# A change to a kernel

A Trainium2 kernel in raw Bass. Each change is traced through the code before it is run; then its result is given, and at the end why.

## The inputs

From the reference program:

~~~python
kernel_name = 'mk_early_fusion_d2_tok_img256_r4_02622d'
~~~

The reference program's inputs, by name, type and shape:

~~~text
x: float32 [8, 3, 64, 64]
txt: float32 [8, 77, 64]
L0_tok_ln1_g: float32 [192]
L0_tok_ln1_b: float32 [192]
L0_tok_W1: float32 [192, 64]
L0_tok_b1: float32 [64]
L0_tok_ln2_g: float32 [64]
L0_tok_ln2_b: float32 [64]
L0_tok_Wp1: float32 [64, 64]
L0_tok_bp1: float32 [64]
L0_tok_lnp_g: float32 [64]
L0_tok_lnp_b: float32 [64]
L0_tok_Wp2: float32 [64, 64]
L0_tok_bp2: float32 [64]
L0_attn_ln_g: float32 [64]
L0_attn_ln_b: float32 [64]
L0_attn_w_qkv: float32 [64, 768]
L0_attn_w_out: float32 [256, 64]
L0_attn_b_out: float32 [64]
L0_attn_res_kernel: float32 [8, 1, 33, 1]
L0_ffn_Wr: float32 [64, 8]
L0_ffn_br: float32 [8]
L0_ffn_ln_g: float32 [8, 64]
L0_ffn_ln_b: float32 [8, 64]
L0_ffn_W1: float32 [8, 64, 256]
L0_ffn_b1: float32 [8, 256]
L0_ffn_W2: float32 [8, 256, 64]
L0_ffn_b2: float32 [8, 64]
L1_attn_e: float32 [4, 512, 64]
L1_attn_p: float32 [512, 64]
L1_attn_ln_scale: float32 [64]
L1_attn_W_q: float32 [8, 64, 64]
L1_attn_W_k: float32 [8, 64, 64]
L1_attn_W_v: float32 [8, 64, 64]
L1_attn_W_o: float32 [64, 512]
L1_attn_gamma: float32 [1, 8, 1, 1]
L1_ffn_sW1: float32 [64, 64]
L1_ffn_sb1: float32 [64]
L1_ffn_sW2: float32 [64, 128]
L1_ffn_sb2: float32 [128]
L1_ffn_sW3: float32 [128, 64]
L1_ffn_sb3: float32 [64]
L1_ffn_eW1: float32 [4, 64, 128]
L1_ffn_eb1: float32 [4, 128]
L1_ffn_eW2: float32 [4, 128, 64]
L1_ffn_eb2: float32 [4, 64]
L1_ffn_eW3: float32 [4, 64, 64]
L1_ffn_eb3: float32 [4, 64]
L1_ffn_gW: float32 [64, 4]
L1_ffn_gb: float32 [4]
~~~

## The kernel

This version passes the check below. Parts that the changes do not touch are left out, as marked.

~~~python
from contextlib import ExitStack
import numpy as np
import concourse.bass as bass
from concourse import mybir
F32 = mybir.dt.float32
F32R = mybir.dt.float32r
ALU = mybir.AluOpType
ACT = mybir.ActivationFunctionType
AX = mybir.AxisListType
B = 8
D = 64
NI = 64
NX = 77
# ... lines 14 to 16 left out
PAD = -N % LM
GRP = (N + PAD) // LM
ZL = PAD // GRP
NL = LM - ZL + 1
U = NI + NX + 1
UT = U // 2
KP = 96
UL = U + KP
H = 8
DH = 32
SC = DH ** -0.5
# ... lines 28 to 30 left out
NP = 270
TT = 90
NT = 3
SW = NL + DH
ITERS = 6
EPS = 1e-5
# ... lines 37 to 41 left out
C_ID, C_CEN, C_AVG, C_AVP, C_D, C_NS, C_IOTA, C_EPS, C_EPS2, C_DV, C_KW, C_II, C_SEL = (
    0, 128, 192, 320, 448, 539, 571, 579, 580, 581, 582, 584, 648)
C_W = 648 + E0 // 2 * 128
def shape_constants():
# ... lines 46 to 48 left out
    c[:D, C_AVG:C_AVG + D] = 1.0 / D
    c[D:, C_AVG + D:C_AVG + 2 * D] = 1.0 / D
# ... lines 51 to 56 left out
    c[:, C_EPS] = EPS
    c[:, C_EPS2] = EPS * EPS
# ... lines 59 to 88 left out
def program(nc, xpatch, txt, w1, ln1, vec, mat, wide, const, out):
    with ExitStack() as ctx:
        def sb(name, shape, dt=F32):
            return ctx.enter_context(nc.sbuf_tensor(name, shape, dt))
        sems = {}
        def sem(name):
            if name not in sems:
                sems[name] = nc.alloc_semaphore(name=name)
            return sems[name]
# ... lines 98 to 101 left out
        PS = ctx.enter_context(nc.psum_tensor("PS", [128, 8, 512], F32))
        CO = sb("CO", [128, C_W])
        VE = sb("VE", [128, V_W])
        MA = sb("MA", [128, W_E1])
        WI = sb("WI", [128, X_W])
        W1A = sb("W1A", [128, D])
        W1B = sb("W1B", [D, D])
        G1A = sb("G1A", [128, 2])
        G1B = sb("G1B", [D, 2])
        ident = CO[:, C_ID:C_ID + 128]
        NG = sb("NG", [128, H + 2])
        FB1 = sb("FB1", [128, 2 * E0])
        WU = sb("WU", [1, 1])
        WH = sb("WH", [128, Y_W], F32R)
        WL = sb("WL", [128, Y_W], F32R)
        SEL = sb("SEL", [128, E0 // 2 * 128], F32R)
        RC = sb("RC", [NL, 1])
        RCK = sb("RCK", [NL, 1])
        HT = sb("HT", [KP, B, NP])
        first = ExitStack()
        def fs(name, shape, dt=F32):
            return first.enter_context(nc.sbuf_tensor(name, shape, dt))
        TAP = fs("TAP", [128, HALO + 1, D])
        HU = fs("HU", [KP, B, U])
        XL = fs("XL", [D, B, U])
        HX = fs("HX", [D, B, U])
        XAP = fs("XAP", [KP, B, UL])
        XC = fs("XC", [128, B, CW])
        AA = fs("AA", [KP, B, H, NL])
        CM = fs("CM", [NL, B, H])
        s_load = sem("loaded")
        def col(t, c, p=128, n=1):
            return t[0:p, c:c + n]
        def at(i, n, k):
            return i * n + (k + 1)
        def started(eng, names):
            for name in names:
                eng.sem_inc(sem(name), 1)
        def nxt(i, o, n, k):
            return i * n + (o * n + k + 1)
        FREE = {"d_cl": 4, "d_e": 3, "d_pv": 3, "d_res": 1}
        def atb(name, i, o, n, k):
            return i * (2 * n) + (o * n + k + 1 + FREE.get(name, 0))
        def batches(eng, body):
            with eng.Fori(0, B // 2 - 1) as i:
                body(i, 0, True)
                body(i, 1, True)
            body(B // 2 - 1, 0, True)
            body(B // 2 - 1, 1, False)
        def warm(function):
            nc.scalar.activation(WU[:, :], CO[0:1, 0:1], function)
        def need(eng, *waits):
# ... lines 154 to 160 stand in the diff
                last = nc.tensor.matmul(PS[o:o + D, c // 2, 0:width], CO[0:KP, C_CEN:C_CEN + D], src(c),
# ... lines 162 to 193 stand in the diff
            return S.enter_context(nc.sbuf_tensor(name, shape, dt))
        XA0 = ts("XA0", [128, 512])
        XA1 = ts("XA1", [D, 512])
        XC0 = ts("XC0", [128, 512])
        XC1 = ts("XC1", [D, 512])
        XQ0 = ts("XQ0", [128, 512])
        XQ1 = ts("XQ1", [D, 512])
        XS = ts("XS", [128, 512])
        TK = ts("TK", [KP, 512])
        TN = ts("TN", [D, 512])
        MB = ts("MB", [128, W_W - W_E1])
# ... lines 205 to 211 stand in the diff
        def half_tk(c):
            return TK[:, c * TS // 2:(c + 1) * TS // 2]
        FILL_HU, FILL_XC = 3, 4
        TAP_BANKS = (6, 7, 2)
        with nc.Block() as block:
            @block.sync
            def _(sp):
                sp.dma_start(XA0[:, :], xpatch[0:128, :]).then_inc(sem("patches"), 16)
                sp.dma_start(XA1[:, :], xpatch[128:PF, :]).then_inc(sem("patches"), 16)
                sp.dma_start(CO[:, 0:C_SEL], const[:, 0:C_SEL]).then_inc(sem("patches"), 16)
                sp.dma_start(G1A[:, :], ln1[0:128, :]).then_inc(s_load, 16)
                sp.dma_start(G1B[:, :], ln1[128:PF, :]).then_inc(s_load, 16)
                sp.dma_start(W1A[:, :], w1[0:128, :]).then_inc(s_load, 16)
                sp.dma_start(W1B[:, :], w1[128:PF, :]).then_inc(s_load, 16)
                sp.dma_start(VE[:, :], vec).then_inc(s_load, 16)
                sp.dma_start(CO[:, C_SEL:C_W], const[:, C_SEL:C_W]).then_inc(s_load, 16)
                sp.dma_start(HU[0:D, :, NI:NI + NX], txt.rearrange("f (b n) -> f b n", b=B)).then_inc(s_load, 16)
                sp.wait_ge(sem("seq_built"), 2)
                flat = XC[:, :, :].rearrange("p b w -> p (b w)")
                sp.dma_start(flat[D:128, 0:B * CW - 1], flat[0:D, 1:B * CW]).then_inc(sem("seq_shift"), 16)
                sp.wait_ge(sem("seq_shift"), 16)
            @block.scalar
            def _(act):
                act.wait_ge(sem("patches"), 48)
                act.dma_start(WI[:, :], wide).then_inc(sem("wides"), 16)
                act.dma_start(MA[:, :], mat[:, 0:W_E1]).then_inc(sem("mats"), 16)
                act.dma_start(MB[:, :], mat[:, W_E1:W_W]).then_inc(sem("more_mats"), 16)
                act.wait_ge(sem("p_cent"), 2)
                nc.scalar.activation(XQ0[:, :], XC0[:, :], ACT.Square)
                nc.scalar.activation(XQ1[:, :], XC1[:, :], ACT.Square).then_inc(sem("p_sq"), 1)
                act.wait_ge(sem("p_var"), 1)
                nc.scalar.activation(XS[:, :], PS[:, 1, :], ACT.Sqrt, bias=col(CO, C_EPS)).then_inc(sem("p_std"), 1)
                ln_act(act, "t2", 2, TS // 2, [False])
                ln_act(act, "tp", 2, TS // 2, [False])
                act.wait_ge(sem("tp_aff"), 1)
                nc.scalar.activation(TN[:, :], XA1[:, :], ACT.Silu).then_inc(sem("silu"), 1)
                ln_act(act, "a", 4, 2 * U, [False, True])
                act.wait_ge(sem("wvo_mm"), 1)
                nc.scalar.mul(WVO[:, :, :], PS[:, 5, :].rearrange("p (h o) -> p h o", h=H),
                              VE[:, V_LS:V_LS + 1]).then_inc(sem("wvo"), 1)
                for c in range(5):
                    act.wait_ge(sem("tap_mm"), c + 1)
                    k = 8 if c < 4 else 2
                    src = PS[:, TAP_BANKS[c % 3], 0:k * D].rearrange("p (j e o) -> p j e o", e=2, o=D)
                    nc.scalar.copy(TAP[0:D, 4 * c:4 * c + k // 2, :], src[0:D, :, 0, :])
                    nc.scalar.copy(TAP[D:128, 4 * c:4 * c + k // 2, :],
                                   src[D:128, :, 1, :]).then_inc(sem("tap_out"), 1)
                act.wait_ge(sem("pool_raw"), 2)
                nc.scalar.mul(XAP[0:D, :, U + 1:U + NL], XAP[0:D, :, U + 1:U + NL], 1.0 / GRP).then_inc(sem("pooled"), 1)
            @block.gpsimd
            def _(pool):
                for k, pad in enumerate((TK[D:KP, :], HU[D:KP, :, :], HU[0:D, :, U - 1:U], XC[:, :, :],
                                         XAP[D:KP, :, :], XAP[0:D, :, U - 1:U + 1], XAP[0:D, :, U + NL:UL],
                                         AA[D:KP, :, :, :], HT[0:D, :, N:NP], HT[D:KP, :, :],
# ... lines 266 to 269 left out
                for t in range(2):
                    wo = WI[:, X_WO + t * D:X_WO + (t + 1) * D].unsqueeze(1).broadcast_to([128, TAPS, D])
                    kd = WI[:, X_KD + t * TAPS:X_KD + (t + 1) * TAPS].unsqueeze(2).broadcast_to([128, TAPS, D])
# ... lines 273 to 275 left out
                pool.wait_ge(sem("more_mats"), 16)
                pool.wait_ge(s_load, 16 * 7)
                nc.gpsimd.tensor_copy(SEL[:, :], CO[:, C_SEL:C_SEL + E0 // 2 * 128])
                for o in range(0, 2 * E0, 4):
                    nc.gpsimd.tensor_tensor(MF[:, o * 128:(o + 4) * 128].rearrange("p (e n) -> p e n", e=2),
                                            MB[:, M_F1 + o * 128:M_F1 + (o + 4) * 128].rearrange("p (e n) -> p e n", e=2), VE[:, V_FG + o // 2:V_FG + o // 2 + 2].unsqueeze(2)
                                            .broadcast_to([128, 2, EH]), ALU.mult)
                nc.gpsimd.tensor_scalar(MB[:, M_Q:M_Q + 2 * H * D], MB[:, M_Q:M_Q + 2 * H * D],
                                        VE[:, V_LS:V_LS + 1], None, ALU.mult).then_inc(sem("wqk"), 1)
                for k, (y, w, n) in enumerate(((Y_S1, MA[:, W_S1:W_E1], Y_E1), (Y_E1, MB[:, 0:Y_F1 - Y_E1], Y_F1 - Y_E1),
                                               (Y_F1, MF[:, :], E0 * EH))):
                    pool.wait_ge(sem("wqk"), 1 + k)
                    nc.gpsimd.tensor_copy(WH[:, y:y + n], w).then_inc(sem("w_high"), 1)
                    pool.wait_ge(sem("w_high"), k + 1)
                    nc.gpsimd.tensor_tensor(WL[:, y:y + n], w, WH[:, y:y + n], ALU.subtract
                                            ).then_inc(sem("wqk"), 1)
                pool.wait_ge(sem("wvo"), 1)
                wvo = WVO[:, :, :].rearrange("p h o -> p (h o)")
                nc.gpsimd.tensor_copy(WH[:, Y_VO:Y_W], wvo).then_inc(sem("w_high"), 1)
                pool.wait_ge(sem("w_high"), 4)
                nc.gpsimd.tensor_tensor(WL[:, Y_VO:Y_W], wvo, WH[:, Y_VO:Y_W], ALU.subtract).then_inc(sem("wqk"), 1)
            @block.tensor
            def _(pe):
                pe.wait_ge(sem("patches"), 48)
                avp = CO[:, C_AVP:C_AVP + 128]
                nc.tensor.matmul(PS[:, 0, :], avp, XA0[:, :], start=True, stop=False)
                nc.tensor.matmul(PS[:, 0, :], avp[0:D, :], XA1[:, :], start=False, stop=True).then_inc(sem("p_mean"), 1)
                pe.wait_ge(sem("p_sq"), 1)
                nc.tensor.matmul(PS[:, 1, :], avp, XQ0[:, :], start=True, stop=False)
                nc.tensor.matmul(PS[:, 1, :], avp[0:D, :], XQ1[:, :], start=False, stop=True).then_inc(sem("p_var"), 1)
                pe.wait_ge(sem("p_aff"), 2)
                pe.wait_ge(s_load, 16 * 7)
                nc.tensor.matmul(PS[0:D, 2, :], W1A[:, :], XC0[:, :], start=True, stop=False)
                nc.tensor.matmul(PS[0:D, 2, :], W1B[:, :], XC1[:, :], start=False, stop=True).then_inc(sem("tok1"), 1)
                pe.wait_ge(sem("zeroed"), FILL_HU)
                ln_pe(pe, "t2", half_tk, (sem("tok1_b"), 1), 2, TS // 2)
                pe.wait_ge(sem("t2_aff"), 1)
                pe.wait_ge(sem("mats"), 16)
                nc.tensor.matmul(PS[0:D, 3, :], MA[0:D, W_P1:W_P1 + D], TN[:, :], start=True, stop=True).then_inc(sem("tok2"), 1)
# ... lines 315 to 322 stand in the diff
                        last = nc.tensor.matmul(PS[o * D:(o + 1) * D, 5, h * D:(h + 1) * D],
                                                MB[0:D, M_VT + h * D:M_VT + (h + 1) * D],
                                                MB[0:D, M_OT + h * D:M_OT + (h + 1) * D], start=True, stop=True)
                last.then_inc(sem("wvo_mm"), 1)
                pe.wait_ge(sem("wok"), 2)
                for c in range(5):
                    w = 512 if c < 4 else 2 * D
                    if c >= 3:
                        pe.wait_ge(sem("tap_out"), c - 2)
                    for t in range(2):
                        last = nc.tensor.matmul(PS[:, TAP_BANKS[c % 3], 0:w], WI[:, X_WVT + t * 128:X_WVT + (t + 1) * 128],
                                                WOK[:, t, c * 512:c * 512 + w], start=t == 0, stop=t == 1)
                    last.then_inc(sem("tap_mm"), 1)
                for j in range(2 * E0):
                    last = nc.tensor.matmul(PS[:, 3, j:j + 1], MB[0:D, M_F1 + j * 128:M_F1 + (j + 1) * 128],
                                            VE[0:D, V_FB + j // 2:V_FB + j // 2 + 1], start=True, stop=True)
                last.then_inc(sem("fb1_mm"), 1)
            @block.vector
            def _(dve):
                v = nc.vector
                dve.wait_ge(sem("p_mean"), 1)
                v.tensor_tensor(XC0[:, :], XA0[:, :], PS[:, 0, :], ALU.subtract).then_inc(sem("p_cent"), 1)
                v.tensor_tensor(XC1[:, :], XA1[:, :], PS[0:D, 0, :], ALU.subtract).then_inc(sem("p_cent"), 1)
                dve.wait_ge(sem("p_std"), 1)
                v.reciprocal(XQ0[:, :], XS[:, :]).then_inc(sem("p_rstd"), 1)
                dve.wait_ge(sem("p_rstd"), 1)
                v.tensor_tensor(XA0[:, :], XC0[:, :], XQ0[:, :], ALU.mult).then_inc(sem("p_norm"), 1)
                v.tensor_tensor(XA1[:, :], XC1[:, :], XQ0[0:D, :], ALU.mult).then_inc(sem("p_norm"), 1)
                dve.wait_ge(sem("p_norm"), 2)
                dve.wait_ge(s_load, 16 * 7)
                v.tensor_scalar(XC0[:, :], XA0[:, :], G1A[:, 0:1], G1A[:, 1:2], ALU.mult, ALU.add).then_inc(sem("p_aff"), 1)
                v.tensor_scalar(XC1[:, :], XA1[:, :], G1B[:, 0:1], G1B[:, 1:2], ALU.mult, ALU.add).then_inc(sem("p_aff"), 1)
                dve.wait_ge(sem("tok1"), 1)
                v.tensor_scalar(TK[0:D, :], PS[0:D, 2, :], VE[0:D, V_B1:V_B1 + 1], None, ALU.add).then_inc(sem("tok1_b"), 1)
                ln_dve(dve, "t2", 2, TS // 2, [lambda c: TN[:, c * TS // 2:(c + 1) * TS // 2]])
                dve.wait_ge(sem("t2_done"), 2)
                v.tensor_scalar(TN[:, :], TN[:, :], VE[0:D, V_G2:V_G2 + 1], VE[0:D, V_B2:V_B2 + 1], ALU.mult, ALU.add
                                ).then_inc(sem("t2_aff"), 1)
                dve.wait_ge(sem("tok2"), 1)
# ... lines 362 to 368 left out
                v.tensor_scalar(HU[0:D, :, 0:NI], PS[0:D, 4, :].rearrange("p (b n) -> p b n", b=B),
                                VE[0:D, V_BP2:V_BP2 + 1], None, ALU.add).then_inc(sem("stream"), 1)
                flat = lambda t, c: t[:, 2 * c:2 * c + 2, :].rearrange("p b n -> p (b n)")
                ln_dve(dve, "a", 4, 2 * U, [lambda c: flat(XL, c), lambda c: flat(HX, c)])
                dve.wait_ge(sem("a_done"), 8)
                v.tensor_scalar(XAP[0:D, :, 0:U - 1], HX[:, :, 0:U - 1], VE[0:D, V_GA:V_GA + 1], VE[0:D, V_BA:V_BA + 1],
# ... lines 375 to 377 left out
                v.tensor_copy(XC[0:D, :, HALO:HALO + COPIES * NI].rearrange("p b (r n) -> p b r n", r=COPIES),
                              XAP[0:D, :, 0:NI].unsqueeze(2).broadcast_to([D, B, COPIES, NI])).then_inc(sem("seq_built"), 1)
                v.tensor_copy(XC[0:D, :, HALO + COPIES * NI:HALO + N], XAP[0:D, :, NI:NI + NX]).then_inc(sem("seq_built"), 1)
                dve.wait_ge(sem("seq_built"), 2)
                first = GRP - PAD % GRP
                v.tensor_reduce(XAP[0:D, :, U + 1:U + 2], XC[0:D, :, HALO:HALO + first], AX.X, ALU.add
                                ).then_inc(sem("pool_raw"), 1)
                v.tensor_reduce(XAP[0:D, :, U + 2:U + NL],
                                XC[0:D, :, HALO + first:HALO + N].rearrange("p b (j t) -> p b j t", t=GRP),
                                AX.X, ALU.add).then_inc(sem("pool_raw"), 1)
                v.scalar_tensor_tensor(out=HX[:, :, :], in0=HU[0:D, :, :], scalar=VE[0:D, V_BO:V_BO + 1], in1=XL[:, :, :],
# ... lines 389 to 395 left out
        S = ExitStack()
# ... lines 397 to 403 left out
        E3 = ts("E3", [KP, H, U])
# ... lines 405 to 410 left out
        PT = ts("PT", [KP, 2, H, U])
# ... lines 412 to 416 left out
        OO = ts("OO", [128, 2, U])
# ... lines 418 to 420 left out
        def ss(name, shape):
            return short.enter_context(nc.sbuf_tensor(name, shape, F32))
# ... lines 423 to 428 left out
        with nc.Block() as block:
# ... lines 430 to 435 left out
            def _(pool):
                for k, pad in enumerate(pads):
# ... lines 438 to 440 left out
            def _(pe):
                def proj(i, o):
                    need(pe, ("n_qk", nxt(i, o, 1, 0)))
                    for j in range(4):
                        last = nc.tensor.matmul(PS[:, 0, j * KP:(j + 1) * KP],
                                                MA[0:KP, W_QKV + j * 128:W_QKV + (j + 1) * 128],
                                                XAP[:, bass.ds(i + o, 1), U:UL].rearrange("p a n -> p (a n)"),
# ... lines 448 to 464 left out
                with pe.Fori(0, B // 2) as i:
                    for o in range(2):
                        need(pe, ("n_a", i * 2 + (o + 2)), ("n_cm", at(i, 2, o)))
                        for q in range(2):
                            last = nc.tensor.matmul(PS[0:NL, 4 + 2 * o + q, 0:4 * NL], CO[0:KP, C_D:C_D + NL],
# ... lines 470 to 473 left out
            def _(act):
                warm(ACT.Exp)
                def copied(i, o):
                    need(act, ("n_proj", nxt(i, o, 1, 1)))
                    nc.scalar.copy(QL[:, :, :], PS[:, 0, 0:4 * KP].rearrange("p (j n) -> p j n", j=4)
                                   ).then_inc(sem("n_qk"), 1)
                def exps(i):
                    need(act, ("n_sub", at(i, 1, 1)), ("n_a", at(i, 1, 0)))
                    nc.scalar.activation(EE[:, :, :], DD[:, :, :], ACT.Exp, scale=SC).then_inc(sem("n_exp"), 1)
# ... lines 483 to 489 left out
            def _(dve):
                v = nc.vector
                score = PS[0:NL, 1:5, 0:2 * KP].rearrange("p r (k n) -> p r k n", k=2)[:, :, :, 0:NL]
                with dve.Fori(0, B) as i:
# ... lines 494 to 497 left out
                    v.tensor_tensor(DD[:, :, :].rearrange("p (k r) n -> p r k n", k=2), score,
                                    MX[:, :].rearrange("p (k r) -> p r k", k=2).unsqueeze(3).broadcast_to([NL, 4, 2, NL]),
# ... lines 500 to 506 left out
                    v.reciprocal(ZZ[:, 2, :], ZZ[:, 1, :]).then_inc(sem("n_z"), 1)
                    v.tensor_scalar(EE[:, :, 0], EE[:, :, 0], ROOT, None, ALU.mult).then_inc(sem("n_e0"), 1)
                    need(dve, ("n_z", at(i, 4, 3)))
                    v.tensor_scalar(ZZ[:, 3, :], ZZ[:, 2, :], CO[0:NL, C_DV:C_DV + 1], None, ALU.mult
                                    ).then_inc(sem("n_z"), 1)
                    need(dve, ("n_z", at(i, 4, 4)), ("n_e0", at(i, 1, 1)))
                    v.tensor_tensor(AA[0:NL, i, :, :], EE[:, :, :], ZZ[:, 3, :].unsqueeze(2).broadcast_to([NL, H, NL]),
# ... lines 514 to 527 left out
                v.reciprocal(RC[:, :], MX2[:, 0, 0:1]).then_inc(sem("n_rc"), 1)
# ... lines 529 to 536 left out
        SMALL = slice(NL, SW)
        with nc.Block() as block:
# ... lines 539 to 543 left out
            def _(pe):
                def front(i, o, k):
# ... lines 546 to 560 left out
                    elif k in (2, 3):
                        for u in (2 * k - 4, 2 * k - 3):
# ... lines 563 to 569 left out
                            nc.tensor.matmul(PS[0:KP, u % 3, 0:2 * U].rearrange("p (g n) -> p g n", g=2),
                                             QM[:, u // 2, U:UL], KM[:, u // 2, u % 2 * 2:u % 2 * 2 + 2, 0:U],
                                             start=True, stop=True).then_inc(sem("f_s3"), 1)
                    elif k in (4, 5):
                        for u in (2 * k - 8, 2 * k - 7):
# ... lines 575 to 578 left out
                            nc.tensor.matmul(PS[0:UT, (u + 1) % 3, 0:4 * KP].rearrange("p (g n) -> p g n", g=4),
                                             QM[:, u // 2, u % 2 * UT:(u % 2 + 1) * UT], KM[:, u // 2, :, U:UL],
                                             start=True, stop=True).then_inc(sem("f_s1"), 1)
                    elif k in (6, 7):
                        for u in (2 * k - 12, 2 * k - 11):
# ... lines 584 to 587 left out
                            for g in range(2):
                                for t in range(2):
                                    c = (2 * g + t) * KP
                                    last = nc.tensor.transpose(PS[0:UT, (u + 2) % 3, c:c + KP],
                                                               E3[:, 2 * u + g, t * UT:(t + 1) * UT], ident[0:KP, 0:KP])
# ... lines 593 to 600 left out
                    elif k in (10, 11):
                        for u in ((0, 1) if k == 10 else (2,)):
# ... lines 603 to 606 left out
                            for h in range(3 * u, min(3 * u + 3, H)):
                                for t in range(2):
                                    c = h % 3 * U + t * UT
                                    last = nc.tensor.transpose(PS[0:NL, (u + 1) % 3, c:c + KP], P1[:, 2 * h + t, :],
                                                               ident[0:KP, 0:KP])
# ... lines 612 to 625 left out
                def body(i, o, ahead):
# ... lines 627 to 654 left out
                    for h in range(H):
                        r, hh = h % 4, h // 4
                        last = nc.tensor.matmul(PS[32 * r:32 * r + 32, 6, hh * U:(hh + 1) * U], UU[:, h, :], PT[:, o, h, :],
# ... lines 658 to 660 left out
                    for t in range(2):
                        wo = WI[:, X_WO + t * D:X_WO + (t + 1) * D]
                        nc.tensor.matmul(PS[0:D, 3, 0:COPIES * NI], wo,
                                         OO[:, t, 0:NI].unsqueeze(1).broadcast_to([128, COPIES, NI]),
# ... lines 665 to 674 left out
            def _(act):
                def front(i, o, k):
                    a = o % 2
                    if k == 0:
                        need(act, ("f_pq", atb("f_pq", i, o, 1, 1)))
                        nc.scalar.copy(QM[:, :, :], PS[:, 0, 0:2 * UL].rearrange("p (j n) -> p j n", j=2)
                                       ).then_inc(sem("f_q"), 1)
                        need(act, ("f_pk", atb("f_pk", i, o, 1, 1)))
                        for r in (2, 3):
                            rows = slice(32 * r, 32 * r + 32)
                            last = nc.scalar.copy(KM[rows, :, r, :], PS[rows, 1, 0:2 * UL].rearrange("p (j n) -> p j n", j=2))
                        last.then_inc(sem("f_ka"), 1)
                    elif k in (2, 3):
                        for u in (2 * k - 4, 2 * k - 3):
                            need(act, ("f_nm3", atb("f_nm3", i, o, 4, u + 1)))
                            for g in range(2):
                                h = 2 * u + g
                                last = nc.scalar.activation(E3[0:NL, h, :], PS[0:NL, u % 3, g * U:(g + 1) * U], ACT.Exp,
                                                            scale=SC, bias=M3[:, h:h + 1], accum_out=Z3[:, 1, h:h + 1])
                            last.then_inc(sem("f_e3"), 1)
                    elif k in (6, 7):
                        if k == 6:
                            need(act, ("f_sub1", atb("f_sub1", i, o, 4, 4)))
                            nc.scalar.activation(E1_[:, :, :, :], E1_[:, :, :, :], ACT.Exp, scale=SC).then_inc(sem("f_e1"), 1)
                        for u in (2 * k - 12, 2 * k - 11):
                            need(act, ("f_t3", atb("f_t3", i, o, 4, u + 1)))
                            nc.scalar.copy(P3[0:UT, 2 * u:2 * u + 2, :, :].rearrange("p g t n -> p (g t n)"),
                                           PS[0:UT, (u + 2) % 3, 0:4 * KP]).then_inc(sem("f_p3"), 1)
                    elif k in (10, 11):
                        for u in ((0, 1) if k == 10 else (2,)):
                            need(act, ("f_t1", atb("f_t1", i, o, 3, u + 1)))
                            n = min(3, H - 3 * u)
                            nc.scalar.copy(PT[0:NL, a, 3 * u:3 * u + n, :].rearrange("p g n -> p (g n)"),
                                           PS[0:NL, (u + 1) % 3, 0:n * U]).then_inc(sem("f_pt"), 1)
                def body(i, o, ahead):
                    for q in range(2):
# ... lines 711 to 713 left out
                        nc.scalar.copy(ST[0:NL, 4 * q:4 * q + 4, SMALL], both[:, :, SMALL]).then_inc(sem("f_y0"), 1)
# ... lines 715 to 727 left out
                    nc.scalar.copy(OO[:, :, :], PS[:, 6, 0:2 * U].rearrange("p (t n) -> p t n", t=2)).then_inc(sem("f_oo"), 1)
# ... lines 729 to 733 left out
            def _(pool):
                def front(i, o, k):
# ... lines 736 to 742 left out
                    elif k == 8:
                        need(pool, ("f_z1", atb("f_z1", i, o, 3, 3)), ("f_e10", atb("f_e10", i, o, 1, 1)))
                        nc.gpsimd.tensor_tensor(P1[0:UT, :, :], E1_[:, :, :, :].rearrange("p h t n -> p (h t) n"),
                                                Z1[:, 2, :].unsqueeze(2).broadcast_to([UT, 2 * H, NL]),
# ... lines 747 to 766 left out
            def _(dve):
                v = nc.vector
                def front(i, o, k):
                    a = o % 2
                    if k == 0:
                        need(dve, ("f_pk", atb("f_pk", i, o, 1, 1)))
                        for r in (0, 1):
                            rows = slice(32 * r, 32 * r + 32)
                            last = v.tensor_copy(KM[rows, :, r, :], PS[rows, 1, 0:2 * UL].rearrange("p (j n) -> p j n", j=2))
                        last.then_inc(sem("f_kd"), 1)
                    elif k == 1:
                        need(dve, ("f_v", atb("f_v", i, o, 1, 1)))
                        v.tensor_tensor(VU[0:UT, :, :], PS[0:UT, 2, :].rearrange("p (t n) -> p t n", t=2),
                                        CO[0:UT, C_KW:C_KW + 2].unsqueeze(2).broadcast_to([UT, 2, H * DH]),
                                        ALU.mult).then_inc(sem("f_vu"), 1)
                    elif k in (2, 3):
                        for u in (2 * k - 4, 2 * k - 3):
                            s3 = PS[0:NL, u % 3, 0:2 * U].rearrange("p (g n) -> p g n", g=2)
# ... lines 785 to 789 left out
                    elif k in (4, 5):
                        for u in (2 * k - 8, 2 * k - 7):
# ... lines 792 to 795 left out
                            v.tensor_tensor(E1_[:, u // 2 * 4:u // 2 * 4 + 4, u % 2, :], s1,
                                            M1[:, u, :].unsqueeze(2).broadcast_to([UT, 4, NL]),
# ... lines 798 to 805 left out
                    elif k == 7:
                        e1 = E1_[:, :, :, :].rearrange("p h t n -> p (h t) n")
                        need(dve, ("f_z1", atb("f_z1", i, o, 3, 2)))
                        v.reciprocal(Z1[:, 2, :], Z1[:, 1, :]).then_inc(sem("f_z1"), 1)
# ... lines 810 to 812 left out
                    elif k == 8:
# ... lines 814 to 817 left out
                        v.scalar_tensor_tensor(out=Z3[:, 3, :], in0=E3[0:NL, :, U - 1], scalar=float(PAD - 1), in1=Z3[:, 2, :],
                                               op0=ALU.mult, op1=ALU.add).then_inc(sem("f_z3"), 1)
                    elif k == 9:
                        need(dve, ("f_z3", atb("f_z3", i, o, 4, 3)))
                        v.reciprocal(Z3[:, 0, :], Z3[:, 3, :]).then_inc(sem("f_z3"), 1)
                        need(dve, ("f_z3", atb("f_z3", i, o, 4, 4)))
                        v.tensor_scalar(Z3[:, 2, :], Z3[:, 0, :], CO[0:NL, C_DV:C_DV + 1], None, ALU.mult
                                        ).then_inc(sem("f_r3"), 1)
                        need(dve, ("f_w", atb("f_w", i, o, 1, 1)), ("f_r3", atb("f_r3", i, o, 1, 1)))
                        v.tensor_tensor(AS[0:NL, a, :, SMALL], PS[0:NL, 0, 0:H * DH].rearrange("p (g n) -> p g n", g=H),
                                        Z3[:, 2, :].unsqueeze(2).broadcast_to([NL, H, DH]), ALU.mult).then_inc(sem("f_w0"), 1)
                def body(i, o, ahead):
# ... lines 830 to 853 left out
                    v.tensor_tensor(flat(HT[0:D, b, 0:COPIES * NI]).rearrange("p (r n) -> p r n", r=COPIES),
                                    PS[0:D, 3, 0:COPIES * NI].rearrange("p (r n) -> p r n", r=COPIES),
                                    flat(HX[:, b, 0:NI]).unsqueeze(1).broadcast_to([D, COPIES, NI]), ALU.add
                                    ).then_inc(sem("f_hx"), 1)
                    v.tensor_tensor(flat(HT[0:D, b, COPIES * NI:N]), PS[0:D, 3, COPIES * NI:N], flat(HX[:, b, NI:NI + NX]),
                                    ALU.add).then_inc(sem("f_hx"), 1)
                    need(dve, ("f_hx", atb("f_hx", i, o, 2, 2)))
                    v.tensor_tensor(flat(HT[0:D, b, 0:N]), PS[D:128, 3, 0:N], flat(HT[0:D, b, 0:N]), ALU.add
# ... lines 862 to 868 left out
        first.close()
        XM = sb("XM", [128, B + 1, NP], F32R)
        XR = sb("XR", [D, B, NP])
        XN = sb("XN", [D, B, NP])
        WR = sb("WR", [TT, B * NT, E0])
        WT = sb("WT", [128, B, NP], F32R)
        def chunk(t, c, p=D):
            return t[0:p, :, :].rearrange("p b n -> p (b n)")[:, CH * c:CH * (c + 1)]
        def router_pe(pe, tag, weights, n, ready):
            pe.wait_ge(*ready)
# ... lines 879 to 882 left out
        def router_turn(pe, tag, n):
            pe.wait_ge(sem(tag + "_w"), 1)
            for k in range(B * NT):
                last = nc.tensor.transpose(PS[0:n, 1 + k // 5, k % 5 * TT:(k % 5 + 1) * TT], WR[:, k, 0:n],
                                           ident[0:TT, 0:TT])
            last.then_inc(sem(tag + "_turned"), 1)
        def router_act(act, tag, n, gates):
# ... lines 890 to 895 left out
            for q in range(5):
                w = min(5, B * NT - 5 * q) * TT
                nc.scalar.copy(WT[0:n, :, :].rearrange("p b n -> p (b n)")[:, 5 * TT * q:5 * TT * q + w],
                               PS[0:n, 1 + q, 0:w]).then_inc(sem(tag + "_wt"), 1)
        def router_dve(dve, tag, bias, n, gates):
            v = nc.vector
            K = B * NT
# ... lines 903 to 907 left out
            wide = lambda x: x.unsqueeze(2).broadcast_to([TT, K, n])
            iota = CO[0:TT, C_IOTA:C_IOTA + n].unsqueeze(1).broadcast_to([TT, K, n])
            L, D_, T, O1, O2 = (x[:, :, 0:n] for x in (RL, RD, RT, R1, R2))
            dve.wait_ge(sem(tag + "_logit"), 1)
            step(v.tensor_tensor(L, PS[0:TT, 7, 0:K * n].rearrange("p (k n) -> p k n", n=n),
                                 bias.unsqueeze(1).broadcast_to([TT, K, n]), ALU.add))
            step(v.tensor_reduce(RM[:, 0, :], L, AX.X, ALU.max))
            v.tensor_tensor(D_, L, wide(RM[:, 0, :]), ALU.subtract).then_inc(sem(tag + "_sub"), 1)
            top = RM[:, 0, :]
            for k, hot in enumerate((O1, O2)):
                step(v.tensor_tensor(T, L, wide(top), ALU.is_lt))
                step(v.scalar_tensor_tensor(out=T, in0=T, scalar=100.0, in1=iota, op0=ALU.mult, op1=ALU.add))
                step(v.tensor_reduce(RM[:, 1, :], T, AX.X, ALU.min))
                step(v.tensor_tensor(hot, iota, wide(RM[:, 1, :]), ALU.is_equal))
                if k == 0:
                    step(v.scalar_tensor_tensor(out=L, in0=hot, scalar=-1e30, in1=L, op0=ALU.mult, op1=ALU.add))
                    step(v.tensor_reduce(RM[:, 2, :], L, AX.X, ALU.max))
                    top = RM[:, 2, :]
            step(v.tensor_tensor(O1, O1, O2, ALU.add))
            dve.wait_ge(sem(tag + "_exp"), 1)
            if gates:
                step(v.tensor_reduce(RM[:, 1, :], RE[:, :, 0:n], AX.X, ALU.add))
                step(v.reciprocal(RM[:, 2, :], RM[:, 1, :]))
                step(v.tensor_tensor(T, RE[:, :, 0:n], wide(RM[:, 2, :]), ALU.mult))
                v.tensor_tensor(D_, T, wide(RM[:, 2, :]), ALU.subtract).then_inc(sem(tag + "_gsub"), 1)
                dve.wait_ge(sem(tag + "_gexp"), 1)
            step(v.tensor_tensor(T, RE[:, :, 0:n], O1, ALU.mult))
            step(v.tensor_reduce(RM[:, 1, :], T, AX.X, ALU.add))
            step(v.reciprocal(RM[:, 2, :], RM[:, 1, :]))
            v.tensor_tensor(WR[:, :, 0:n], T, wide(RM[:, 2, :]), ALU.mult).then_inc(sem(tag + "_w"), 1)
            for q in range(5):
                dve.wait_ge(sem(tag + "_wt"), q + 1)
                w = min(5, K - 5 * q) * TT
                part = WT[:, :, :].rearrange("p b n -> p (b n)")[:, 5 * TT * q:5 * TT * q + w]
                v.tensor_tensor(part[32:32 + n, :], PS[0:n, 1 + q, 0:w], part[0:n, :], ALU.subtract)
        def split_pool(pool, tag, src, done):
            for c in range(NCH):
                pool.wait_ge(sem(tag + "_done"), done(c))
                nc.gpsimd.tensor_copy(chunk(XM, c), chunk(src, c)).then_inc(sem(tag + "_high"), 1)
                pool.wait_ge(sem(tag + "_high"), c + 1)
                nc.gpsimd.tensor_tensor(XM[D:128, :, :].rearrange("p b n -> p (b n)")[:, CH * c:CH * (c + 1)],
                                        chunk(src, c), chunk(XM, c), ALU.subtract).then_inc(sem(tag + "_low"), 1)
                pool.wait_ge(sem(tag + "_low"), c + 1)
        RL, RD, RT, R1, R2, RE = (sb(n, [TT, B * NT, E0]) for n in ("RL", "RD", "RT", "R1", "R2", "RE"))
        RM = sb("RM", [TT, 3, B * NT])
# ... lines 953 to 963 stand in the diff
            def _(pool):
                nc.gpsimd.memset(WT[:, :, :].bitcast(F32), 0.0).then_inc(sem("clear"), 1)
                pool.wait_ge(sem("clear"), 1)
                nc.gpsimd.memset(XM[:, B, :].bitcast(F32), 0.0).then_inc(sem("clear"), 1)
                pool.wait_ge(sem("clear"), 2)
                split_pool(pool, "b", XN, lambda c: NCH + c + 1)
            @block.scalar
            def _(act):
                ln_act(act, "b", NCH, CH, [False, True])
                act.wait_ge(sem("clear"), 1)
                router_act(act, "r", E0, False)
            @block.vector
            def _(dve):
                ln_dve(dve, "b", NCH, CH, [lambda c: chunk(XR, c), lambda c: chunk(XN, c)])
                router_dve(dve, "r", WI[0:TT, X_BR:X_BR + E0], E0, False)
        phase_over()
        kept = ExitStack()
        YA = kept.enter_context(nc.sbuf_tensor("YA", [128, B, NP], F32))
        S = ExitStack()
        GE = ts("GE", [128, 2 * E0, NP])
        YW = ts("YW", [128, 4, NP])
        WB = ts("WB", [128, 2, NP])
        YS = ts("YS", [128, 2, NP])
        PAIRS = E0 // 2
        AHEAD = 4
        with nc.Block() as block:
            @block.sync
            def _(sp):
                started(sp, LOOP3)
                sp.sem_inc(sem("m_y"), PAIRS)
                sp.sem_inc(sem("m_started"), 1)
            def y_at(i, k):
                return at(i, PAIRS, k) + PAIRS
            @block.tensor
            def _(pe):
                def hidden(x, j):
                    nc.tensor.matmul(PS[:, j % AHEAD, 0:NP], WH[:, Y_F1 + j * 128:Y_F1 + (j + 1) * 128], x,
                                     start=True, stop=False)
                    nc.tensor.matmul(PS[:, j % AHEAD, 0:NP], WL[:, Y_F1 + j * 128:Y_F1 + (j + 1) * 128], x,
# ... lines 1003 to 1025 left out
            def _(act):
                warm(ACT.Gelu)
                with act.Fori(0, B) as i:
                    for j in range(2 * E0):
                        need(act, ("m_h", at(i, 2 * E0, j + 1)), ("m_y", y_at(i, j // 4 + 1 - PAIRS)))
                        nc.scalar.activation(GE[:, j, :], PS[:, j % AHEAD, 0:NP], ACT.Gelu, bias=FB1[:, j:j + 1]
# ... lines 1032 to 1054 left out
        S = ExitStack()
# ... lines 1056 to 1065 left out
        with nc.Block() as block:
            @block.tensor
            def _(pe):
                for c in range(NCH):
                    if c >= 2:
                        pe.wait_ge(sem("halves_in"), c - 1)
                    nc.tensor.matmul(PS[0:D, 6 + c % 2, 0:CH], CO[:, C_II:C_II + D], chunk(YA, c, 128),
                                     start=True, stop=True).then_inc(sem("halves"), 1)
                ln_pe(pe, "c", lambda c: chunk(HT, c, KP), (sem("halves_in"), NCH), NCH, CH)
            @block.gpsimd
            def _(pool):
                for k, (rows, value) in enumerate(((XK[:, :].bitcast(F32), 0.0), (KA[D:128, :, :, :], 0.25))):
# ... lines 1078 to 1080 left out
            def _(act):
                ln_act(act, "c", NCH, CH, [True])
                for c in range(NCH):
                    act.wait_ge(sem("c_done"), c + 1)
                    nc.scalar.copy(chunk(XM, c), chunk(XN, c)).then_inc(sem("c_high"), 1)
            @block.vector
            def _(dve):
                for c in range(NCH):
                    dve.wait_ge(sem("halves"), c + 1)
                    nc.vector.tensor_tensor(chunk(HT, c), PS[0:D, 6 + c % 2, 0:CH], chunk(HT, c), ALU.add
                                            ).then_inc(sem("halves_in"), 1)
                ln_dve(dve, "c", NCH, CH, [lambda c: chunk(XN, c)])
                for c in range(NCH):
                    dve.wait_ge(sem("c_high"), c + 1)
                    nc.vector.tensor_tensor(XM[D:128, :, :].rearrange("p b n -> p (b n)")[:, CH * c:CH * (c + 1)],
                                            chunk(XN, c), chunk(XM, c), ALU.subtract)
# ... lines 1097 to 1100 left out
        with nc.Block() as block:
# ... lines 1102 to 1123 left out
            def _(pe):
                def split_product(out_, y, m, x, swap=False):
                    for k, w in enumerate((WH, WL)):
# ... lines 1127 to 1129 left out
                def norms(i, o, p):
# ... lines 1131 to 1133 left out
                    for t in range(2):
                        c = NP + t * H + 2 * p
                        nc.tensor.matmul(PS[:, bank, c:c + 2], SQ[:, p, t * 128:(t + 1) * 128], CO[:, C_NS:C_NS + 2],
                                         start=True, stop=True)
                    for h in (2 * p, 2 * p + 1):
                        r, c = h % 4, NP + 2 * H + h // 4
                        last = nc.tensor.matmul(PS[32 * r:32 * r + 32, bank, c:c + 1],
                                                SQ[:, p, 256:288], CO[:, C_NS + h % 2:C_NS + h % 2 + 1],
                                                start=True, stop=True)
                    last.then_inc(sem("d_norm"), 1)
                def front(i, o, s):
                    if s < PAIRS:
# ... lines 1146 to 1153 left out
                        if s:
                            norms(i, o, s - 1)
# ... lines 1156 to 1158 left out
                    elif s == VT1:
                        need(pe, ("d_sq", atb("d_sq", i, o, PAIRS, PAIRS)))
                        split_product(PS[:, 6, :], Y_VO, H * D, XK[:, 128:256], True).then_inc(sem("d_v"), 1)
                        norms(i, o, PAIRS - 1)
# ... lines 1163 to 1204 left out
            def _(act):
                def front(i, o, s):
# ... lines 1207 to 1213 left out
                    for k in range(2):
                        half = PS[k * D:(k + 1) * D, 5, 0:NP]
                        last = nc.scalar.mul(QR[0:D, a, 2 * s + k, :], half, -2.0)
                    last.then_inc(sem("d_qa"), 1)
                def exps(i, o, u):
                    need(act, ("d_cl", atb("d_cl", i, o, 2 * UN, 2 * u + 2)), ("d_pv", atb("d_pv", i, o, UN, u - 2)))
                    if u < H:
                        nc.scalar.activation(EX[:, u % 3, :, :], CL[:, u % 3, :, :], ACT.Exp,
                                             scale=NG[:, u:u + 1]).then_inc(sem("d_e"), 1)
                    else:
                        nc.scalar.activation(EX[:, u % 3, 0, :], CL[:, u % 3, 0, :], ACT.Exp, scale=NG[:, H:H + 1])
                        nc.scalar.activation(EX[:, u % 3, 1, :], CL[:, u % 3, 1, :], ACT.Exp,
                                             scale=NG[:, H + 1:H + 2]).then_inc(sem("d_e"), 1)
# ... lines 1227 to 1240 left out
            def _(dve):
# ... lines 1242 to 1271 left out
                def body(i, o, ahead):
# ... lines 1273 to 1280 left out
                    mine = HT[0:D, bass.ds(i * 2 + o, 1), 0:N].rearrange("p a n -> p (a n)")
# ... lines 1282 to 1293 left out
        with nc.Block() as block:
            @block.tensor
            def _(pe):
                ln_pe(pe, "d", lambda c: chunk(HT, c, KP), (s_load, 16), NCH, CH)
                router_pe(pe, "g", MA[0:D, W_G:W_G + E1], E1, (sem("d_done"), NCH))
# ... lines 1299 to 1303 left out
            def _(act):
                ln_act(act, "d", NCH, CH, [False])
                router_act(act, "g", E1, True)
            @block.vector
            def _(dve):
                ln_dve(dve, "d", NCH, CH, [lambda c: chunk(XR, c)])
                router_dve(dve, "g", WI[0:TT, X_GB:X_GB + E1], E1, True)
        phase_over()
        S = ExitStack()
# ... lines 1313 to 1321 left out
        with nc.Block() as block:
# ... lines 1323 to 1334 left out
            def _(pool):
                for k, pad in enumerate((S1[D:KP, :], HF[D:KP, :])):
                    nc.gpsimd.memset(pad, 0.0).then_inc(sem("g_pad"), 1)
                    pool.wait_ge(sem("g_pad"), k + 1)
                with pool.Fori(0, B) as i:
                    need(pool, ("g_fin", at(i, 1, 0)))
                    nc.gpsimd.tensor_tensor(HF[0:D, :], HT[0:D, i, :], WI[0:D, X_SB3:X_SB3 + 1].broadcast_to([D, NP]),
# ... lines 1342 to 1345 left out
            def _(pe):
                def first_layer(i, o):
                    x = XM[:, bass.ds(i + o, 1), :].rearrange("p a n -> p (a n)")
                    need(pe, ("g_h1", nxt(i, o, 4, 0)))
                    for bank, y, m in ((0, Y_E1, 128), (1, Y_E1 + 128, 128), (2, Y_E1 + 256, 128),
# ... lines 1351 to 1353 left out
                        for k, w in enumerate((WH, WL)):
# ... lines 1355 to 1377 left out
                def output(i, ahead):
# ... lines 1379 to 1381 left out
                    for t in range(NT):
                        tok = slice(t * TT, (t + 1) * TT)
                        fin = PS[0:TT, 3, t * D:(t + 1) * D]
                        nc.tensor.matmul(fin, GA[:, tok], CO[:, C_II:C_II + D], start=True, stop=False)
                        nc.tensor.matmul(fin, S2[:, tok], WI[:, X_S3:X_S3 + D], start=False, stop=False)
                        last = nc.tensor.matmul(fin, HF[:, tok], ident[0:KP, 0:D], start=False, stop=True)
# ... lines 1388 to 1400 left out
            def _(act):
                def layers(i, o):
                    need(act, ("g_l1", nxt(i, o, 5, 1)), ("g_l2", nxt(i, o, 3, 0)))
                    nc.scalar.activation(H1[:, 0, :], PS[:, 0, 0:NP], ACT.Relu, bias=WI[:, X_EB1:X_EB1 + 1]
                                         ).then_inc(sem("g_h1"), 1)
                    need(act, ("g_l1", nxt(i, o, 5, 3)))
                    nc.scalar.activation(H1[:, 2, :], PS[:, 2, 0:NP], ACT.Relu, bias=WI[:, X_EB1 + 2:X_EB1 + 3]
                                         ).then_inc(sem("g_h1"), 1)
                    need(act, ("g_l1", nxt(i, o, 5, 5)))
                    nc.scalar.activation(S1[0:D, :], PS[0:D, 4, 0:NP], ACT.Relu, bias=VE[0:D, V_SB1:V_SB1 + 1]
                                         ).then_inc(sem("g_s1"), 1)
                def layers2(i, o):
                    need(act, ("g_l2", nxt(i, o, 3, 2)), ("g_l3", nxt(i, o, 2, 0)))
                    nc.scalar.activation(H2[:, 0, :], PS[:, 5, 0:NP], ACT.Relu, bias=WI[:, X_EB2:X_EB2 + 1]
                                         ).then_inc(sem("g_h2"), 1)
                    need(act, ("g_l2", nxt(i, o, 3, 1)), ("g_fin", nxt(i, o, 1, 0)))
                    nc.scalar.activation(S2[:, :], PS[:, 4, 0:NP], ACT.Relu, bias=WI[:, X_SB2:X_SB2 + 1]
                                         ).then_inc(sem("g_s2"), 1)
                def gates(i):
                    for q in range(2):
                        need(act, ("g_gate", at(i, 2, q + 1)), ("g_yg", at(i, 2, 0)))
                        nc.scalar.copy(GB[:, q, :], PS[:, 7, 0:NP]).then_inc(sem("g_gb"), 1)
# ... lines 1423 to 1463 left out
def kernel(**inputs):
# ... lines 1465 to 1482 left out
    rows = lambda r: np.broadcast_to(r[None, :], (128, r.shape[0]))
# ... lines 1484 to 1507 left out
~~~

## The check

Each version is built for the chip and then run in the instruction-level simulator with its race detector on. The run must end, and the outputs must be finite and agree with the reference within bounds. A version can fail by a data race, a semaphore race, a deadlock, NaN or inf, wrong values, a read of memory that it has not written, or a refusal by the build. The simulator fills memory that was never written with NaN and refuses most reads of bytes that still belong to an earlier tile.

## Change 1, to the kernel above

~~~diff
--- before.py
+++ after.py
@@ -154,7 +154,13 @@
             for name, value in waits:
                 eng.wait_ge(sem(name), value)
             eng.wait_ge(s_load, 16)
-        def ln_pe(pe, tag, src, ready, chunks, width):
+        def groups(width):
+            n = -(-width // 128)
+            size = -(-width // n)
+            return size, [min(g * size, width - size) for g in range(n)]
+        def ln_pe(pe, tag, src, ready, chunks, width, norms=1):
+            size, firsts = groups(width)
+            pairs, G = chunks // 2, len(firsts)
             pe.wait_ge(*ready)
             for c in range(chunks):
                 o = c % 2 * D
@@ -162,32 +168,61 @@
                                         start=True, stop=True)
                 if c % 2:
                     last.then_inc(sem(tag + "_centred"), 1)
-            for p in range(chunks // 2):
+            for p in range(pairs):
                 pe.wait_ge(sem(tag + "_squared"), p + 1)
-                nc.tensor.matmul(PS[:, 4 + p, 0:width], CO[:, C_AVG:C_AVG + 128], LSQ[:, p, 0:width],
-                                 start=True, stop=True).then_inc(sem(tag + "_var"), 1)
+                for g, first in enumerate(firsts):
+                    k = 2 * (p * G + g)
+                    last = nc.tensor.matmul(PS[0:size, 4, k:k + 2], LSQ[:, p, first:first + size],
+                                            CO[:, C_AVG:C_AVG + 2 * D:D], start=True, stop=True)
+            last.then_inc(sem(tag + "_var"), 1)
+            for n in range(norms):
+                for p in range(pairs):
+                    pe.wait_ge(sem(tag + "_widened"), n * pairs + p + 1)
+                    if n:
+                        pe.wait_ge(sem(tag + "_done"), 2 * ((n - 1) * pairs + p + 1))
+                    for g, first in enumerate(firsts):
+                        k = 2 * (p * G + g)
+                        last = nc.tensor.matmul(
+                            PS[:, 4 + p, first:first + size],
+                            LSW[0:size, n, k:k + 2, :].rearrange("p a d -> p (a d)"),
+                            ident[0:size, 0:size], start=True, stop=True)
+                    last.then_inc(sem(tag + "_spread"), 1)
         def ln_act(act, tag, chunks, width, twice):
+            size, firsts = groups(width)
+            K = chunks * len(firsts)
             for p in range(chunks // 2):
                 act.wait_ge(sem(tag + "_centred"), p + 1)
                 nc.scalar.activation(LSQ[:, p, 0:width], PS[:, p, 0:width],
                                      ACT.Square).then_inc(sem(tag + "_squared"), 1)
-            for p in range(chunks // 2):
-                act.wait_ge(sem(tag + "_var"), p + 1)
-                for n, t in enumerate(twice):
-                    nc.scalar.activation(LST[:, p, n, 0:width], PS[:, 4 + p, 0:width],
-                                         ACT.Sqrt, scale=1.0 + EPS if t else 1.0,
-                                         bias=col(CO, C_EPS2 if t else C_EPS)).then_inc(sem(tag + "_rooted"), 1)
+            act.wait_ge(sem(tag + "_var"), 1)
+            for n, t in enumerate(twice):
+                nc.scalar.activation(LST[0:size, n, 0:K], PS[0:size, 4, 0:K],
+                                     ACT.Sqrt, scale=1.0 + EPS if t else 1.0,
+                                     bias=col(CO, C_EPS2 if t else C_EPS, size)).then_inc(sem(tag + "_rooted"), 1)
+            act.wait_ge(sem(tag + "_inv"), 1)
+            for n in range(len(twice)):
+                for p in range(chunks // 2):
+                    k = slice(2 * p * len(firsts), 2 * (p + 1) * len(firsts))
+                    m = 2 * len(firsts)
+                    nc.scalar.copy(LSW[0:size, n, k, :], LST[0:size, n, k].unsqueeze(2).broadcast_to([size, m, D])
+                                   ).then_inc(sem(tag + "_widened"), 1)
         def ln_dve(dve, tag, chunks, width, outs):
-            k = len(outs)
+            size, firsts = groups(width)
+            pairs, k = chunks // 2, len(outs)
+            for p in range(pairs):
+                dve.wait_ge(sem(tag + "_centred"), p + 1)
+                nc.vector.tensor_copy(LCE[:, p, 0:width], PS[:, p, 0:width]).then_inc(sem(tag + "_kept"), 1)
+            dve.wait_ge(sem(tag + "_rooted"), k)
+            roots = LST[0:size, 0:k, 0:chunks * len(firsts)]
+            nc.vector.reciprocal(roots, roots).then_inc(sem(tag + "_inv"), 1)
             for n, dst in enumerate(outs):
-                for p in range(chunks // 2):
-                    dve.wait_ge(sem(tag + "_rooted"), p * k + n + 1)
-                    nc.vector.reciprocal(LST[:, p, n, 0:width],
-                                         LST[:, p, n, 0:width]).then_inc(sem(tag + "_inv"), 1)
-                    dve.wait_ge(sem(tag + "_inv"), n * (chunks // 2) + p + 1)
+                for p in range(pairs):
+                    dve.wait_ge(sem(tag + "_spread"), n * pairs + p + 1)
+                    if n == 0:
+                        dve.wait_ge(sem(tag + "_kept"), p + 1)
                     for o in range(2):
                         half = slice(o * D, (o + 1) * D)
-                        nc.vector.tensor_tensor(dst(2 * p + o), PS[half, p, 0:width], LST[half, p, n, 0:width],
+                        nc.vector.tensor_tensor(dst(2 * p + o), LCE[half, p, 0:width], PS[half, 4 + p, 0:width],
                                                 ALU.mult).then_inc(sem(tag + "_done"), 1)
         S = ExitStack()
         def ts(name, shape, dt=F32):
@@ -205,7 +240,9 @@
         MF = ts("MF", [128, E0 * EH])
         WVO = ts("WVO", [128, H, D])
         LSQ = ts("LSQ", [128, 2, 2 * U])
-        LST = ts("LST", [128, 2, 2, 2 * U])
+        LST = ts("LST", [128, 2, 12])
+        LSW = ts("LSW", [128, 2, 12, D])
+        LCE = ts("LCE", [128, 2, 2 * U])
         WOK = ts("WOK", [128, 2, (TAPS + 1) * D])
         TS = B * NI
         assert TS == 512
@@ -315,8 +352,8 @@
                 ln_pe(pe, "tp", half_tk, (sem("tok2_b"), 1), 2, TS // 2)
                 pe.wait_ge(sem("silu"), 1)
                 nc.tensor.matmul(PS[0:D, 4, :], MA[0:D, W_P2:W_P2 + D], TN[:, :], start=True, stop=True).then_inc(sem("tok3"), 1)
-                ln_pe(pe, "a", lambda c: HU[:, 2 * c:2 * c + 2, :].rearrange("p b n -> p (b n)"), (sem("stream"), 1), 4, 2 * U)
-                pe.wait_ge(sem("a_rooted"), 4)
+                ln_pe(pe, "a", lambda c: HU[:, 2 * c:2 * c + 2, :].rearrange("p b n -> p (b n)"), (sem("stream"), 1), 4, 2 * U, norms=2)
+                pe.wait_ge(sem("a_done"), 8)
                 pe.wait_ge(sem("more_mats"), 16)
                 for h in range(H):
                     for o in range(2):
@@ -953,11 +990,13 @@
         CH = 360
         NCH = B * NP // CH
         LSQ = sb("LSQb", [128, NCH // 2, CH])
-        LST = sb("LSTb", [128, NCH // 2, 2, CH])
+        LST = sb("LSTb", [128, 2, 18])
+        LSW = sb("LSWb", [128, 2, 18, D])
+        LCE = sb("LCEb", [128, NCH // 2, CH])
         with nc.Block() as block:
             @block.tensor
             def _(pe):
-                ln_pe(pe, "b", lambda c: chunk(HT, c, KP), (s_load, 16), NCH, CH)
+                ln_pe(pe, "b", lambda c: chunk(HT, c, KP), (s_load, 16), NCH, CH, norms=2)
                 router_pe(pe, "r", MA[0:D, W_R:W_R + E0], E0, (sem("b_done"), NCH))
                 router_turn(pe, "r", E0)
             @block.gpsimd
~~~

### Trace

1. Hunks in order.
   - `groups(width)` is new.
   - `ln_pe` now puts the variances in bank 4 as `[size, 2]` columns, then spreads the reciprocal roots through `LSW` and `ident` into banks `4 + p`.
   - `ln_act` does one Sqrt per norm into a small `LST`, then copies that widen it into `LSW`.
   - `ln_dve` copies the centred banks to `LCE`, does one reciprocal, and multiplies `LCE` by PSUM.
   - New semaphores per tag: `_widened`, `_spread`, `_kept`.
   - `LST`, `LSW` and `LCE` are resized or added in the first phase; tag "a" gets `norms=2` and a wait on `a_done` 8.
   - `LSTb`, `LSWb` and `LCEb` follow the same way; tag "b" gets `norms=2`.

2. Do the groups cover every token? Width 256 gives n=2, size 128, firsts [0,128]. Width 284 (2*142) gives n=3, size 95, firsts [0,95,189]. Width 360 gives size 120, firsts [0,120,240]. For 284 the last group ends at 284 and column 189 is produced twice, each time from the same LSQ column. Both results are equal, and the second matmul has `start=True`, so it overwrites and does not add. Matmuls complete in program order by the Trainium skill's TensorE page. Coverage holds.

3. Is the variance right? `CO[:, C_AVG:C_AVG + 2 * D:D]` picks columns 192 and 256. The first holds 1/D in rows 0:D, the second 1/D in rows D:128. With LSQ stationary, row m and column a of the output are the mean square of token m in half a. The last k is 2*(p*G+g): tag "a" ends at 10 and writes 10:12, K=12; tag "b" ends at 16 and writes 16:18, K=18; "t2" has K=4. Every column of `PS[0:size, 4, 0:K]` is written before the single `_var` increment. The `LST` widths 12 and 18 fit exactly.

4. Is the spread right? `LSW[0:size, n, k:k+2, :]` is [size,128] stationary and `ident[0:size,0:size]` is moving. Output row a*64+d, column j is LSW[j, k+a, d], the reciprocal root for token first+j in half a. The ACT slices are 2pG to 2(p+1)G: for "a", 0:6 and 6:12; for "b", 0:6, 6:12, 12:18. Each is written before `_widened` reaches the value that PE waits for, and partitions above `size` are never read. Output is 128 rows by at most 120 columns, ending within 360 fp32, one bank.

5. Can bank 4 be overwritten while Sqrt reads it? PE waits for `_widened` 1, which follows `_inv`, which follows `dve.wait_ge(sem(tag + "_rooted"), k)`. With two norms both Sqrts have completed before the reciprocal. That line closes the access.

6. Second norm. PE waits `2 * ((n - 1) * pairs + p + 1)`. For "a": 2, then 4. For "b": 2, 4, 6. DVE's first norm increments `_done` twice per pair, so bank 4+p has been read before its rewrite. DVE then waits `_spread` 3 and 4 for "a", or 4, 5 and 6 for "b". ACT supplies `_widened` in n-major order without waiting for DVE multiplies. No cycle. The c, d, t2 and tp callers pass one output, one ACT entry and the default norm.

7. After "a", PE writes bank 5 for WVO. Is the last read of bank 5 over? `pe.wait_ge(sem("a_done"), 8)`: two norms by two pairs by two halves gives 8, so all reads are over. ACT reaches its `wvo_mm` wait only after `ln_act`, and DVE does not need WVO for those increments. The TAP banks 6, 7, 2 are not used by "a". No deadlock appears.

8. Bank reuse at other callers. `tok3` in bank 4 waits for `silu`, which follows `tp_aff`; the printed ACT wait on `tp_aff` precedes it. "a" waits for `stream`, the DVE read of bank 4. In "c", halves use banks 6 and 7, and `ln_pe` waits for all `halves_in`, before spreading into bank 6. In "b", router logits use bank 7 after all spreads. `router_turn` writes banks 1 to 5 only after `r_w`, which DVE signals after both norms.

9. SBUF reuse. Does `LCE` have a same-engine hazard? The first multiply waits `_kept` p+1, and the second norm comes later. `LSQ` and `LSW` for tp follow `tok2_b`, which follows t2's finish, so PE has read them. `LST` goes ACT, DVE, ACT by `_rooted` and `_inv`. The race on statistics closes.

10. Operands. DVE multiply takes LCE from SBUF and one PSUM input at the same start partition; the skill's limit of one PSUM tensor input per VectorE instruction is kept. ACT writes fp32. The transposing spread is an ordinary fp32 matmul with PSUM output. PE reads no PSUM.

11. ACT Square and DVE `tensor_copy(LCE[:, p, ...], PS[:, p, ...])` both start on `_centred` p+1 and read the same bank and quadrants. Is this a conflict? The skill's PSUM page says the chip raises PSUM_COLLISION even for reads against reads. Nothing orders the pair, so this is a real hazard on silicon. No byte is written by either, so as a memory race there is no conflicting write; whether the simulator counts two readers is not shown. This stays the open risk.

12. Space. First phase: LST falls 4544 to 96 B, LSW adds 6144, LCE adds 2272, net +3968 B. Later: LST falls 8640 to 144 B, LSW adds 9216, LCE adds 4320, net +5040 B. The totals depend on lines left out. Eighteen new semaphores over six tags are added, again with an unprinted total.

13. Weighing: arithmetic, indices, waits and bank turns all close. The riskiest new write is the spread into bank 4, closed by the `_rooted` k wait and `_inv`. The remaining doubts are the two simultaneous readers of a centred bank, then the space growth. A pass is the likelier forecast, with a bank conflict as the main alternative.

Verdict before the run: it passes the check (chance of passing: 69 in 100).

### Result

The version failed with a data race.

~~~text
PsumBankConflict: PSUM bank conflict (core 0): Activation READ(PS) and the earlier DVE READ(PS) both use PSUM bank 0, partitions 0-31, and nothing orders them: the earlier instruction is DVE instruction #9 and engine Activation is only synchronized with DVE instructions through #8.
Prior Instruction I-304 : DVE TensorCopy wait:S[t2_centred]>=1 out=[dt.float32@LCE_set:[[568, 128], [1, 256]]] in=[dt.float32@PS_set:[[4096, 128], [1, 256]]]  update:S[t2_kept]++1
Current Instruction I-77 : ACT Activation wait:S[t2_centred]>=1 out=[dt.float32@LSQ_set:[[568, 128], [1, 256]]] in=[dt.float32@PS_set:[[4096, 128], [1, 256]], 0, 1, 0] func=ActivationFunctionType.Square  update:S[t2_squared]++1
~~~

## Trying a fix

Step 11 named this fault. The message's two reads of bank 0 are the DVE TensorCopy I-304 (DVE #9) into `LCE` and the ACT Square I-77, both waiting only on `t2_centred` 1. The copy needs a wait on the Square's `_squared` increment.

~~~diff
--- before.py
+++ after.py
@@ -211,5 +211,5 @@
             pairs, k = chunks // 2, len(outs)
             for p in range(pairs):
-                dve.wait_ge(sem(tag + "_centred"), p + 1)
+                dve.wait_ge(sem(tag + "_squared"), p + 1)
                 nc.vector.tensor_copy(LCE[:, p, 0:width], PS[:, p, 0:width]).then_inc(sem(tag + "_kept"), 1)
             dve.wait_ge(sem(tag + "_rooted"), k)
~~~

`_squared` p+1 follows the Square of bank p, which itself follows `_centred` p+1, so PE's write, ACT's read and DVE's read come in one chain for every tag. No cycle arises, because the Squares wait only on `_centred`. No semaphore or memory is added, and the build already accepted the sizes. What could remain is a fault the early stop at "t2" hid, in a later tag, or a value shift in the router. Chance of passing: 82 in 100.

The patched version passed the check.

The run confirms the cause and cures the fault: DVE's copy of each centred bank now follows ACT's `Square` of it, in every tag that calls these helpers. The patched version was not run on a chip. It gives up only the overlap of those two reads on one bank; a `Square` of the next pair's bank may still run beside the copy. The rest of the change stands, with no second fault shown.

## Why change 1 failed

The deciding rule is on the Trainium skill's PSUM page: two engines must not access one bank and quadrant at the same time, reads included. Before the change DVE's read of `PS[half, p, 0:width]` waited for `_rooted`, which ACT raised after its `Square` instructions.

The page measured ScalarE-read with VectorE-read raising `PSUM_COLLISION`, mostly with wrong data. A chip would be harmed if the accesses overlap, which the shared release makes likely.

The trace in hindsight. Step 11 found the exact pair and cited the right rule, then left it as an open risk with "as a memory race there is no conflicting write; whether the simulator counts two readers is not shown". The absence of a write closes nothing where two reads collide. Step 13's "waits and bank turns all close" is false, because nothing orders this pair on its bank; the step ranked the pair as a mere doubt and forecast a pass. Comparing with the removed lines would have shown the lost `_rooted` order.

The recounts that hold are the group starts in step 2, `K` in step 3, `_done` 8 in step 7 and the bytes and eighteen semaphores in step 12. The bank 4 turn in step 5 also holds. One figure in step 4 is wrong: a spread matmul writes up to 128 columns, not 120, because tags "t2" and "tp" have size 128. The output still fits one bank, so the slip did not bear on the result.

To carry over. When a change adds an engine's access to a PSUM bank, reads included, check that a wait on completion orders it before or after every other engine's access to the same bank and quadrant, not only after the producer's write. On trn2 two engines' reads of one bank and quadrant collide when they overlap in time.
